# A change to a kernel

A Trainium2 kernel in raw Bass. Each change is traced through the code before it is run; then its result is given, and at the end why.

## The inputs

From the reference program:

~~~python
kernel_name = 'mk_adaln_d1_jaxref_r4_52f4b9'
_drawn_inputs = setup_inputs
def setup_inputs(seed: int=0):
    np.random.seed(seed)
    _w = jnp.asarray
    def _L0_attn_setup():
        import jax, jax.numpy as jnp
        import numpy as np
        EPS = 1e-15
        HEAD_DIM = 32
        PAD_VAL = 1.0
        key = jax.random.key(seed)
        k1, k2, k3, k4 = jax.random.split(key, 4)
        B, N, C = (2, 1024, 512)
        s = 1.0 / np.sqrt(C).astype(np.float32)
        x = jax.random.normal(k1, (B, N, C), jnp.float32)
        w_qkv = jax.random.normal(k2, (3 * C, C), jnp.float32) * s
        w_proj = jax.random.normal(k3, (C, C), jnp.float32) * s
        b_proj = jax.random.normal(k4, (C,), jnp.float32) * 0.01
        return {'x': x, 'w_qkv': w_qkv, 'w_proj': w_proj, 'b_proj': b_proj}
    _L0_attn_in = _L0_attn_setup()
    def _L0_ffn_setup():
        import jax, jax.numpy as jnp
        import numpy as np
        TOP_K = 2
        key = jax.random.key(seed)
        ks = jax.random.split(key, 4)
        G, S, F, E, H = (4, 512, 512, 8, 512)
        return {'x': jax.random.normal(ks[0], (G, S, F), dtype=jnp.float32), 'router_logits': jax.random.normal(ks[1], (F, E), dtype=jnp.float32) * 0.02, 'gating_einsum': jax.random.normal(ks[2], (E, 2, H, F), dtype=jnp.float32) * 0.02, 'linear': jax.random.normal(ks[3], (E, H, F), dtype=jnp.float32) * 0.02, 'per_expert_scale': jnp.ones((E,), dtype=jnp.float32), 'router_scale': jnp.ones((F,), dtype=jnp.float32)}
    _L0_ffn_in = _L0_ffn_setup()
    _L0_c = _w((lambda *s: np.random.randn(*s).astype(np.float32) * 0.05)(2, 512))
    _L0_wmod = _w((lambda *s: np.random.randn(*s).astype(np.float32) * 0.05)(512, 6 * 512) * 512 ** (-0.5))
    _d = {'L0_attn_x': _L0_attn_in['x'], 'L0_attn_w_qkv': _L0_attn_in['w_qkv'], 'L0_attn_w_proj': _L0_attn_in['w_proj'], 'L0_attn_b_proj': _L0_attn_in['b_proj'], 'L0_ffn_router_logits': _L0_ffn_in['router_logits'], 'L0_ffn_gating_einsum': _L0_ffn_in['gating_einsum'], 'L0_ffn_linear': _L0_ffn_in['linear'], 'L0_ffn_per_expert_scale': _L0_ffn_in['per_expert_scale'], 'L0_ffn_router_scale': _L0_ffn_in['router_scale'], 'L0_c': _L0_c, 'L0_wmod': _L0_wmod}
    _x0 = _d['L0_attn_x']
    _d['L0_attn_x'] = jax.random.normal(jax.random.fold_in(jax.random.key(seed), 1), (2, 4096, 512), dtype=_x0.dtype)
    del _x0
    return _d
def setup_inputs(seed=0):
    import zlib
    import numpy as np
    out = dict(_drawn_inputs(seed))
    spreads = {'L0_ffn_per_expert_scale': (1.0, 0.6), 'L0_ffn_router_scale': (1.0, 0.6)}
    factors = {'L0_attn_w_qkv': 8.0,
     'L0_attn_w_proj': 7.993,
     'L0_attn_b_proj': 8.0,
     'L0_ffn_router_logits': 6.807,
     'L0_ffn_gating_einsum': 5.853,
     'L0_ffn_linear': 5.858,
     'L0_c': 4.628,
     'L0_wmod': 4.646}
    for name, (base, spread) in spreads.items():
        noise = np.random.default_rng([zlib.crc32(name.encode()), seed]).standard_normal(out[name].shape)
        drawn = base * np.exp(spread * noise) if base else spread * noise
        out[name] = jnp.asarray(drawn.astype(out[name].dtype))
    for name, factor in factors.items():
        out[name] = (out[name] * factor).astype(out[name].dtype)
    return out
~~~

## The kernel

This version passes the check below. Parts that the changes do not touch are left out, as marked.

~~~python
from contextlib import ExitStack
import numpy as np
import concourse.bass as bass
from concourse import mybir
F32 = mybir.dt.float32
F32R = mybir.dt.float32r
BF16 = mybir.dt.bfloat16
I32 = mybir.dt.int32
U32 = mybir.dt.uint32
ALU = mybir.AluOpType
ACT = mybir.ActivationFunctionType
AX = mybir.AxisListType
P = 128
B, S, C = 2, 4096, 512
E, H = 8, 512
HEAD = 32
NT = B * S
FC = C // P
GT = 512
TPG = GT // P
NG = NT // GT
GPB = NG // B
HG = C // P
# ... lines 24 to 28 left out
EW = FC * 2 * H + (H // P) * C
DOWN = FC * 2 * H
QW = 1536
QPE = EW // QW
CAP = NT + P
ROW = 528
W_AT, TOK_AT = C, C + E
META = 12
ITEMS = (2 * NT + E * (P - 1)) // P
RING = 4
SCAT = 16 * 2 * TPG
PASSES = ((0, 0), (0, 1), (1, 0))
def at_least(eng, sem, value):
    if isinstance(value, int) and value <= 0:
        return
    eng.wait_ge(sem, value)
# ... lines 45 to 59 stand in the diff
    mod_d = nc.dram_tensor("mod_rows", (B, 6 * C), F32, kind="Internal").ap()
    xs = nc.dram_tensor("expert_rows", (E * CAP + P, ROW), F32, kind="Internal").ap()
    keep, ph1, ph2, ph3 = ExitStack(), ExitStack(), ExitStack(), ExitStack()
    def sb(stack, name, shape, dt, side=None):
        return stack.enter_context(nc.sbuf_tensor(name, shape, dt, side=side) if side else nc.sbuf_tensor(name, shape, dt))
    def sem(name):
        return keep.enter_context(nc.semaphore(name))
    bank = [keep.enter_context(nc.psum_tensor(f"bank{i}", [P, 512], F32)) for i in range(8)]
    ident = sb(keep, "ident", [P, P], F32)
    before = sb(keep, "before", [P, P], BF16)
# ... lines 70 to 72 left out
    iota_e = sb(keep, "iota_e", [P, E], F32)
    list_at = sb(keep, "list_at", [P, E], F32)
    lane = sb(keep, "lane", [P, 1], F32)
    item_no = sb(keep, "item_no", [P, ITEMS], F32)
    modcol = sb(keep, "modcol", [P, 2 * FC * B], F32)
    modbc = sb(keep, "modbc", [P, B, 4, C], F32)
    bproj = sb(keep, "bproj", [P, C], F32)
    gab = sb(keep, "gab", [P, B, C], F32)
    wproj_f = sb(keep, "wproj_f", [P, FC, C], F32)
    kv = sb(keep, "kv", [P, B, HG, VW], F32)
    rw = sb(keep, "rw", [P, FC, E], F32)
    rscale = sb(keep, "rscale", [P, FC], F32)
    pes_bc = sb(keep, "pes_bc", [P, E], F32)
# ... lines 86 to 91 stand in the diff
    xg = sb(ph1, "xg", [P, TPG, C], F32)
    hf = [sb(ph1, f"hf{i}", [P, FC, P], F32) for i in range(2)]
    h_t = [[sb(ph1, f"h_t{i}_{k}", [P, FC, GT], F32R) for k in ("hi", "lo")] for i in range(2)]
    k_sb = [sb(ph1, f"k_sb{i}", [P, C], F32) for i in range(2)]
# ... lines 96 to 107 left out
    ve = sb(ph1, "ve", [P, TPG], F32)
    lnv = sb(ph1, "lnv", [P, TPG], F32)
    y0 = sb(ph1, "y0", [P, TPG], F32)
    nt1 = sb(ph1, "nt1", [P, TPG], F32)
    nt2 = sb(ph1, "nt2", [P, TPG], F32)
# ... lines 113 to 126 left out
    x1 = sb(ph2, "x1", [P, TPG, C], F32)
    lnt = [sb(ph2, f"lnt{i}", [P, C], F32) for i in range(2)]
    rows = [sb(ph2, f"rows{i}", [P, TPG, ROW], F32) for i in range(2)]
    qb_spare = [rows[0][:, t, 0:C] for t in range(TPG)]
    h2t = sb(ph2, "h2t", [P, TPG, C], F32)
    sq_out = sb(ph2, "sq_out", [P, C], F32)
    lg_t = sb(ph2, "lg_t", [E, GT], F32)
    ss = sb(ph2, "ss", [P, TPG], F32)
    st2 = sb(ph2, "st2", [P, TPG, 6], F32)
# ... lines 136 to 152 stand in the diff
    ph2.close()
    wbuf = sb(ph3, "wbuf", [P, 2 * 2 * EW], F32R)
    xrow = [sb(ph3, f"xrow{i}", [P, ROW], F32) for i in range(RING)]
    x_t = [sb(ph3, f"x_t_{k}", [P, C], F32R) for k in ("hi", "lo")]
# ... lines 157 to 170 left out
    Y_B, H2_B, RB_B, D_B, R_B = bank[0:2], bank[2:4], bank[4:6], bank[6], bank[7]
# ... lines 172 to 177 left out
    s_passed = sem("waits_passed")
    s_id, s_vset, s_cexp, s_silu, s_modpe, s_modrow, s_colpe, s_col = (
        sem("ident_ready"), sem("vector_setup"), sem("c_exp_ready"), sem("silu_ready"), sem("mod_product"),
        sem("mod_row_ready"), sem("mod_col_turned"), sem("mod_col_ready"))
    s_gab = sem("gab_ready")
    s_hi, s_lo, s_elo = sem("split_hi"), sem("qkv_split_lo"), sem("expert_split_lo")
    s_var, s_seed, s_z, s_ln = sem("var_ready"), sem("rstd_seed"), sem("z_ready"), sem("ln1_step")
    s_T, s_hf, s_hhi, s_hlo = sem("z_turned"), sem("h_ready"), sem("h_hi_ready"), sem("h_lo_ready")
    s_q, s_qe = sem("q_done"), sem("q_taken")
    s_k, s_v, s_ke, s_ve, s_vk, s_kv = sem("k_done"), sem("v_done"), sem("k_taken"), sem("v_taken"), sem("kv_done"), sem("kv_added")
    s_aln = sem("scalar_ln_step")
    s_prep, s_kvm, s_kvt, s_kvte, s_mp, s_mf, s_mhi, s_mlo, s_sel = (
        sem("prep_step"), sem("sums_ready"), sem("sums_turned"), sem("turned_sums_taken"), sem("kvp_done"),
        sem("kvp_ready"), sem("kvp_hi_ready"), sem("kvp_lo_ready"), sem("sel_ready"))
    s_q2, s_x2, s_x1st, s_ksum = sem("q_back"), sem("x_back"), sem("x1_stored"), sem("ksum_ready")
    s_den, s_dene, s_aden, s_rec0, s_recstep, s_rec, s_rechi, s_reclo, s_rb, s_on = (
# ... lines 194 to 206 stand in the diff
    s_o, s_cur, s_gb0, s_gbr, s_or, s_add = sem("down_done"), sem("cur_ready"), sem("gb0_ready"), sem("gb_rows_step"), sem("out_rows_ready"), sem("rows_added")
    def wait_apart(eng, sem, value):
        at_least(eng, sem, value)
        if not isinstance(value, int):
            eng.sem_inc(s_passed, 1)
    def group_rows(t, g):
        return t[bass.ds(g * GT, GT), :].rearrange("(t p) c -> p t c", p=P)
    def has(g, ahead):
        return not isinstance(g, int) or g + ahead < NG
# ... lines 216 to 232 left out
    assert GPB == 8
    def phase1_over(eng):
        eng.wait_ge(s_kv, 2 * NG)
        eng.wait_ge(s_qst, 16 * NG)
        eng.wait_ge(s_wst, 32 * E * QPE)
# ... lines 238 to 248 stand in the diff
        sp.dma_start(c_sb[:, :], c_t).then_inc(s_c, 16)
        sp.dma_start(xg[:, :, :], group_rows(x, 0)).then_inc(s_x, 16)
        def load_wmod(m):
            if m in (2, 3):
# ... lines 253 to 282 left out
        def group1(g, par, last=False):
# ... lines 284 to 312 left out
        sp.wait_ge(s_padi, 1)
        sp.dma_start(out[NT:NT + P, :], padrow[:, 0:C]).then_inc(s_zst, 16)
        sp.wait_ge(s_padi, 2)
        sp.dma_start(xs[E * CAP:E * CAP + P, :], padrow[:, :]).then_inc(s_zst, 16)
        def group2(g, par):
# ... lines 318 to 321 left out
            sp.dma_start(group_rows(out, g), x1[:, :, :]).then_inc(s_x1st, 16)
            if more:
                load_x(g + 2, par)
        run_groups2(sp, group2)
# ... lines 326 to 335 stand in the diff
                sp.wait_ge(s_xt, i - RING + 1)
                wait_apart(sp, s_meta, i - RING + 1)
            r = sp.value_load(tables[0:1, 0, bass.ds(i, 1)], min_val=0, max_val=E * CAP)
            sp.dma_start(xrow[at][:, :], xs[bass.ds(r, P), :]).then_inc(s_xr[at], 16)
        def next_weights(i):
            e = sp.value_load(tables[0:1, 1, bass.ds(i, 1)], min_val=0, max_val=E - 1)
            e_after = sp.value_load(tables[0:1, 1, bass.ds(i + 1, 1)], min_val=0, max_val=E - 1)
            of_e = sp.value_load(tables[0:1, 2, bass.ds(i, 1)], min_val=0, max_val=ITEMS)
            def piece(q):
# ... lines 345 to 365 stand in the diff
            next_weights(i - RING)
        first = RING + 1
        with sp.Fori(0, (ITEMS - first) // RING) as j:
            for u in range(RING):
                step(first + RING * j + u, (first + u) % RING)
# ... lines 371 to 374 left out
        sp.wait_ge(s_add, 16 * ITEMS)
    @block.gpsimd
    def _(pool):
# ... lines 378 to 435 left out
        def low_on(g, par, j):
            pool.wait_ge(s_onhi, HG * g + j + 1)
            pool.tensor_tensor(on[par][1][:, j, :], onf[j % 2][:, :], f32(on[par][0][:, j, :]), ALU.subtract).then_inc(s_onlo, 1)
# ... lines 439 to 447 left out
        def number_rows(g, par):
            if not isinstance(g, int) or g:
                wait_apart(pool, s_rowm, 2 * g)
            pool.tensor_copy(rows[par][:, :, TOK_AT].bitcast(I32), tok_no[:, :]).then_inc(s_rowm, 1)
            wait_apart(pool, s_rowm, 2 * g + 1)
            pool.tensor_scalar(tok_no[:, :], tok_no[:, :], float(GT), None, ALU.add).then_inc(s_rowm, 1)
        def scatter(g, par):
            at_least(pool, s_scat, SCAT * g)
            pool.wait_ge(s_dest, g + 1)
            wait_apart(pool, s_rowm, 2 * g + 1)
            for t in range(TPG):
                for k in range(2):
# ... lines 460 to 471 stand in the diff
                low_on(g + 1, 1 - par, 3)
            if not isinstance(g, int) or g:
                scatter(g - 1, 1 - par)
            number_rows(g, par)
        add_bias(0, 0)
# ... lines 477 to 487 stand in the diff
            wait_apart(pool, s_add, 16 * i)
            pool.indirect_dma_start(out=out, out_offset=bass.IndirectOffsetOnAxis(cur_tok[:, 0:1], 0), in_=orow[:, :],
                                    in_offset=None, compute_op=ALU.add).then_inc(s_add, 16)
        item(0)
        with pool.Fori(1, ITEMS) as i:
            item(i)
        pool.wait_ge(s_add, 16 * ITEMS)
    @block.scalar
    def _(act):
# ... lines 497 to 499 left out
        def split_hi(turn, half, dst):
            act.wait_ge(s_raw[half], 16 * (turn + 1))
            act.activation(dst, raw[:, half, :], ACT.Copy).then_inc(s_hi, 1)
# ... lines 503 to 523 left out
        def group1(g, par, last=False):
# ... lines 525 to 565 left out
        def on_hi(g, par, j):
            act.wait_ge(s_on, HG * g + j + 1)
            at_least(act, s_y, TPG * (g - 1))
            act.activation(on[par][0][:, j, :], onf[j % 2][:, :], ACT.Copy).then_inc(s_onhi, 1)
# ... lines 570 to 577 left out
        def square(g, t, par):
            act.wait_ge(s_h2, TPG * g + t + 1)
            at_least(act, s_sq, TPG * g + t)
            if t == 0:
                at_least(act, s_var3, g)
            act.activation(sq_out[:, :], rows[par][:, t, 0:C], ACT.Square, accum_out=ss[:, t:t + 1]).then_inc(s_sq, 1)
        def h2t_copy(g, t):
            act.wait_ge(s_h2t, TPG * g + t + 1)
            act.activation(h2t[:, t, :], H2_B[t % 2][:, :], ACT.Copy).then_inc(s_h2te, 1)
# ... lines 587 to 590 left out
        def rms_seed(g):
# ... lines 592 to 595 left out
            act.activation(y3[:, :], ln3[:, :], ACT.Exp, scale=-0.5).then_inc(s_seed3, 1)
            aln3.end()
        def exps(g):
            act.wait_ge(s_dl, g + 1)
            act.activation(ex[:, :, :], dl[:, :, :], ACT.Exp).then_inc(s_ex, 1)
        def group2(g, par):
            before_it = not isinstance(g, int) or g > 0
            if before_it:
                rms_seed(g - 1)
# ... lines 605 to 625 stand in the diff
            square(g, 2, par)
            square(g, 3, par)
        for b in range(B):
# ... lines 629 to 673 left out
    def _(dve):
        tt, ts, stt = dve.tensor_tensor, dve.tensor_scalar, dve.scalar_tensor_tensor
        dve.memset(kv[:, :, :, :], 0.0).then_inc(s_kv, NG)
# ... lines 677 to 682 left out
        dve.wait_ge(s_cexp, 1)
        setup.did(ts(c_exp[:, :], c_exp[:, :], 1.0, None, ALU.add))
        setup.settle()
# ... lines 686 to 692 stand in the diff
            for t in range(TPG):
                lns.did(dve.bn_stats(st[:, t, :], xg[:, t, :]))
            lns.settle(wait_apart)
            for t in range(TPG):
                lns.did(dve.bn_aggr(mv[:, t, :], st[:, t, :]))
# ... lines 698 to 718 stand in the diff
            at_least(dve, s_hlo, TPG * g + t - 1)
            for f in range(FC):
                at = f * B + batch_of(g)
                last = ts(hf[t % 2][:, f, :], T_B[t % 2][:, f * P:(f + 1) * P], modcol[:, bass.ds(FC * B + at, 1)],
                          modcol[:, bass.ds(at, 1)], ALU.mult, ALU.add)
# ... lines 724 to 726 left out
            tt(h_t[par][1][:, :, t * P:(t + 1) * P], hf[t % 2][:, :, :], f32(h_t[par][0][:, :, t * P:(t + 1) * P]), ALU.subtract).then_inc(s_hlo, 1)
        def split_lo(turn, half, hi, lo):
            dve.wait_ge(s_hi, 2 * turn + half + 1)
            dve.wait_ge(s_raw[half], 16 * (turn + 1))
            tt(lo, raw[:, half, :], f32(hi), ALU.subtract).then_inc(s_lo, 1)
# ... lines 732 to 760 left out
        def group1(g, par, last=False):
# ... lines 762 to 789 left out
        mask = headmask[:, :].unsqueeze(1).to_broadcast([P, HG, P])
# ... lines 791 to 811 left out
        def rec_lo(g):
            dve.wait_ge(s_rechi, g + 1)
            tt(rec_hl[1][:, :], rec[:, :], f32(rec_hl[0][:, :]), ALU.subtract).then_inc(s_reclo, 1)
        def divide(g, par, j):
            dve.wait_ge(s_rb, HG * g + j + 1)
            at_least(dve, s_onlo, HG * g + j - 1)
            tt(onf[j % 2][:, :], RB_B[j % 2][:, :], qb[par][:, j, :], ALU.mult).then_inc(s_on, 1)
        ksum_of(0)
        for b in range(B):
            for a in range(HG):
                dve.wait_ge(s_mp, HG * b + a + 1)
                at_least(dve, s_mlo, HG * (b - 1) + a + 1)
                tt(qb_spare[a][:, :], M_B[a][:, :], modbc[:, b, 0, :], ALU.mult).then_inc(s_mf, 1)
            for a in range(HG):
                dve.wait_ge(s_mhi, HG * b + a + 1)
                tt(kvp[1][:, b, a, :], qb_spare[a][:, :], f32(kvp[0][:, b, a, :]), ALU.subtract).then_inc(s_mlo, 1)
# ... lines 828 to 974 stand in the diff
            its.did(ins)
            its.settle()
        dve.wait_ge(s_ranku, NG)
        dve.wait_ge(s_padi, 2)
        ts(pad_to[:, :], next_row[:, :], lane[:, 0:1], None, ALU.add).then_inc(s_padi, 1)
        step(tt(cnt[:, :], next_row[:, :], list_at[:, :], ALU.subtract))
        step(ts(cnti[:, :], cnt[:, :], 1.0, float(P - 1), ALU.max, ALU.add))
        step(ts(ntli[:, :], cnti[:, :], P.bit_length() - 1, None, ALU.arith_shift_right))
        step(dve.tensor_copy(ntl[:, :], ntli[:, :]))
# ... lines 984 to 1006 stand in the diff
            dve.wait_ge(s_xthi, i + 1)
            at_least(dve, s_u, i)
            tt(x_t[1][:, :], XT_B[:, :], f32(x_t[0][:, :]), ALU.subtract).then_inc(s_xtlo, 1)
        def keep_meta(i, at):
            dve.wait_ge(s_xr[at], 16 * ((i // RING if isinstance(i, int) else i >> 2) + 1))
            dve.tensor_copy(meta[at][:, :], xrow[at][:, W_AT:W_AT + META]).then_inc(s_meta, 1)
        def glu(i):
# ... lines 1014 to 1016 left out
            tt(hact[:, :], U_B[:, :], gact[:, :], ALU.mult).then_inc(s_h, 1)
        def act_lo(i):
            dve.wait_ge(s_hthi, i + 1)
            tt(act_t[1][:, :], HT_B[:, :], f32(act_t[0][:, :]), ALU.subtract).then_inc(s_htlo, 1)
# ... lines 1021 to 1054 left out
    def _(pe):
# ... lines 1056 to 1070 left out
        def turn(g, t):
# ... lines 1072 to 1094 left out
        def group1(g, par, last=False):
# ... lines 1096 to 1176 left out
        def turn_h2(g, par, t):
            pe.wait_ge(s_h2, TPG * g + t + 1)
            at_least(pe, s_h2te, TPG * g + t - 1)
            for f in range(FC):
                last = pe.transpose(H2_B[t % 2][:, f * P:(f + 1) * P], rows[par][:, t, f * P:(f + 1) * P], ident[:, :])
            last.then_inc(s_h2t, 1)
        def logits(g):
            pe.wait_ge(s_h2te, TPG * (g + 1))
            pe.wait_ge(s_dene, min(g + 3, NG) if isinstance(g, int) else g + 3)
            for f in range(FC):
                last = mm(D_B[0:E, :], rw[:, f, :], h2t[:, :, f * P:(f + 1) * P], start=(f == 0), stop=(f == FC - 1))
            last.then_inc(s_lgp, 1)
        def turn_logits(g):
            pe.wait_ge(s_lgt, g + 1)
            wait_apart(pe, s_ranku, g)
            for t in range(TPG):
                last = pe.transpose(R_B[:, t * E:(t + 1) * E], lg_t[:, t * P:(t + 1) * P], ident[0:E, 0:E])
            last.then_inc(s_lg, 1)
        def group2(g, par):
            before_it = not isinstance(g, int) or g > 0
            project(g, par, 0)
            if before_it:
# ... lines 1199 to 1218 stand in the diff
            if has(g, 2):
                denominators(g + 2, par)
        run_groups2(pe, group2)
        for t in range(TPG):
            turn_h2(NG - 1, 1, t)
# ... lines 1224 to 1229 left out
        def weights(e, at):
            base = pe.snap((e & 1) * (2 * EW), min_val=0, max_val=2 * EW)
            return lambda k, f: wbuf[:, bass.ds(base + (at(f) // QW * 2 * QW + k * QW + at(f) % QW), 512)]
        def turn_rows(i, at):
            pe.wait_ge(s_xr[at], 16 * ((i // RING if isinstance(i, int) else i >> 2) + 1))
# ... lines 1235 to 1302 left out
~~~

## The check

Each version is built for the chip and then run in the instruction-level simulator with its race detector on. The run must end, and the outputs must be finite and agree with the reference within bounds. A version can fail by a data race, a semaphore race, a deadlock, NaN or inf, wrong values, a read of memory that it has not written, or a refusal by the build. The simulator fills memory that was never written with NaN and refuses most reads of bytes that still belong to an earlier tile.

## Change 1, to the kernel above

~~~diff
--- before.py
+++ after.py
@@ -45,15 +45,18 @@
 class Steps:
     def __init__(self, eng, sem, each):
         self.eng, self.sem, self.each = eng, sem, each
-    def begin(self, turn):
-        self.base, self.n = turn * self.each, 0
-    def did(self, ins):
+    def begin(self, turn, missing=0):
+        self.base, self.n, self.at = turn * self.each - missing, 0, {}
+    def did(self, ins, name=None):
         self.n += 1
+        self.at[name] = self.n
         ins.then_inc(self.sem, 1)
+    def after(self, name, wait=at_least):
+        wait(self.eng, self.sem, self.base + self.at[name])
     def settle(self, wait=at_least):
         wait(self.eng, self.sem, self.base + self.n)
-    def end(self):
-        assert self.n == self.each, (self.n, self.each)
+    def end(self, missing=0):
+        assert self.n == self.each - missing, (self.n, self.each)
 def build(nc, x, c_t, wmod, wqkv, wproj, b_proj, r_w, r_scale, pes, moe_w, out):
     qd = nc.dram_tensor("q_rows", (NG * P, FC * GT), F32, kind="Internal").ap()
     wd = nc.dram_tensor("expert_split", (E * QPE * P, 2 * QW), F32, kind="Internal").ap()
@@ -86,6 +89,8 @@
     next_row = sb(keep, "next_row", [P, E], F32)
     tok_no = sb(keep, "tok_no", [P, TPG], F32)
     tables = sb(keep, "tables", [P, 3, ITEMS], I32)
+    padrow = sb(keep, "padrow", [P, ROW], F32)
+    pad_to = sb(keep, "pad_to", [P, E], U32)
     wq = [sb(ph1, f"wq_{k}", [P, 3 * FC * C], F32R) for k in ("hi", "lo")]
     raw = sb(ph1, "raw", [P, 2, QW], F32)
     sp_hl = [sb(ph1, f"split_{k}", [P, QW], F32R) for k in ("hi", "lo")]
@@ -136,17 +141,16 @@
     mv2 = sb(ph2, "mv2", [P, TPG, 2], F32)
     ve2, ln2, y2, na2, nb2, rstd2 = (sb(ph2, f"ln2_{i}", [P, TPG], F32) for i in range(6))
     ve3, ln3, y3, na3, nb3, rs3 = (sb(ph2, f"rms_{i}", [P, TPG], F32) for i in range(6))
-    lg, mx, oh0, oh1, mk, dl, ex, pr, ip, wts, pos = (sb(ph2, f"route_{i}", [P, TPG, E], F32) for i in range(11))
+    lg, mx, dl, ex, em, ip, wts, pos = (sb(ph2, f"route_{i}", [P, TPG, E], F32) for i in range(8))
+    oh = sb(ph2, "oh", [P, 2, TPG, E], F32)
     chosen = sb(ph2, "chosen", [P, 2, TPG, E], F32)
     destf = sb(ph2, "destf", [P, 2, TPG], F32)
     ix = sb(ph2, "ix", [P, TPG, E], U32)
-    ixf = sb(ph2, "ixf", [P, TPG, 2], F32)
+    ixf = sb(ph2, "ixf", [P, 2, TPG], F32)
     mkb = sb(ph2, "mkb", [P, TPG, E], BF16)
     se, rse, rn, rng, rrn = (sb(ph2, f"sum_{i}", [P, TPG], F32) for i in range(5))
     dest = [sb(ph2, f"dest{i}", [P, 2, TPG], U32) for i in range(2)]
-    padrow = sb(ph2, "padrow", [P, ROW], F32)
-    pad_to = sb(ph2, "pad_to", [P, E], U32)
-    cnt, ntl, cend, dlt = (sb(ph2, f"cnt_{i}", [P, E], F32) for i in range(4))
+    cnt, ntl, cend = (sb(ph2, f"cnt_{i}", [P, E], F32) for i in range(3))
     cnti = sb(ph2, "cnti", [P, E], I32)
     ntli = sb(ph2, "ntli", [P, E], I32)
     it_e, it_r, it_t, it_k = (sb(ph2, f"it_{i}", [P, ITEMS], F32) for i in range(4))
@@ -194,13 +198,13 @@
         sem("den_done"), sem("den_taken"), sem("scalar_den_step"), sem("recip_seed"), sem("recip_step"), sem("recip_ready"),
         sem("recip_hi_ready"), sem("recip_lo_ready"), sem("recip_spread"), sem("on_ready"))
     s_onhi, s_onlo, s_y, s_xb, s_x1 = sem("on_hi_ready"), sem("on_lo_ready"), sem("proj_done"), sem("xb_ready"), sem("x1_ready")
-    s_ln2, s_var2, s_seed2, s_aln2 = sem("ln2_step"), sem("var2_ready"), sem("rstd2_seed"), sem("scalar_ln2_step")
+    s_step2, s_var2, s_seed2, s_aln2 = sem("vector_step2"), sem("var2_ready"), sem("rstd2_seed"), sem("scalar_ln2_step")
     s_h2, s_sq, s_h2t, s_h2te = sem("h2_ready"), sem("sq_ready"), sem("h2_turned"), sem("h2t_ready")
     s_lgp, s_lgt, s_lg = sem("logits_done"), sem("logits_taken"), sem("logits_turned")
     s_var3, s_seed3, s_aln3, s_ex, s_dl = sem("rms_ready"), sem("rms_seed"), sem("scalar_rms_step"), sem("exp_ready"), sem("logits_less_max")
-    s_r1, s_r2, s_mk, s_rank, s_ranku = sem("route_step"), sem("place_step"), sem("mask_ready"), sem("rank_done"), sem("rank_taken")
+    s_mk, s_rank, s_ranku = sem("mask_ready"), sem("rank_done"), sem("rank_taken")
     s_rowm, s_free, s_dest, s_scat = sem("row_numbers"), sem("rows_free"), sem("dest_ready"), sem("rows_scattered")
-    s_it, s_pad, s_padi = sem("item_step"), sem("pads_scattered"), sem("pad_rows_ready")
+    s_it, s_pad0, s_pad, s_padi = sem("item_step"), sem("first_pads_scattered"), sem("pads_scattered"), sem("pad_rows_ready")
     s_w, s_xt, s_xthi, s_xtlo, s_meta = sem("weights_loaded"), sem("x_turned"), sem("x_hi_ready"), sem("x_lo_ready"), sem("meta_kept")
     s_xr = [sem(f"rows{i}_loaded") for i in range(RING)]
     s_g, s_u, s_ga, s_h, s_ht, s_hthi, s_htlo = sem("gate_done"), sem("up_done"), sem("gelu_ready"), sem("act_ready"), sem("act_turned"), sem("act_hi_ready"), sem("act_lo_ready")
@@ -238,11 +242,11 @@
         eng.wait_ge(s_gab, B)
     def phase2_over(eng):
         eng.wait_ge(s_scat, SCAT * NG)
-        eng.wait_ge(s_pad, 16 * E)
+        eng.wait_ge(s_pad0, 16)
         eng.wait_ge(s_x1st, 16 * NG)
         eng.wait_ge(s_zst, 32)
         eng.wait_ge(s_it, ITEM_STEPS)
-    ITEM_STEPS = 42 + 2 * (E - 1) + 2
+    ITEM_STEPS = 5 + E - 1 + 11
     block = keep.enter_context(nc.Block())
     @block.sync
     def _(sp):
@@ -326,10 +330,11 @@
         def load_piece(e, half, q):
             sp.dma_start(f32(wbuf[:, bass.ds(half * 2 * EW + q * 2 * QW, 2 * QW)]),
                          wd[bass.ds((e * QPE + q) * P, P), :]).then_inc(s_w, 16)
-        def load_weights(e, half):
-            for q in range(QPE):
-                load_piece(e, half, q)
-        load_weights(0, 0)
+        for q in range(QPE // 2):
+            load_piece(0, 0, q)
+        sp.wait_ge(s_scat, SCAT * (NG - 1))
+        for q in range(QPE // 2, QPE):
+            load_piece(0, 0, q)
         phase2_over(sp)
         def load_rows(i, at):
             if not isinstance(i, int) or i >= RING:
@@ -345,21 +350,26 @@
                 wait_apart(sp, s_w, 16 * QPE * (e + 1))
                 wait_apart(sp, s_o, i)
                 nxt = sp.value_load(tables[0:1, 1, bass.ds(i, 1)], min_val=0, max_val=E - 2) + 1
-                if q is None:
-                    q = sp.value_load(tables[0:1, 2, bass.ds(i, 1)], min_val=0, max_val=QPE - 1)
                 load_piece(nxt, nxt & 1, q)
             with sp.If(e > 0):
                 with sp.If(e < E - 1):
-                    with sp.If(of_e < QPE):
-                        piece(None)
-                    with sp.If(e_after > e):
-                        for q in range(1, QPE):
-                            with sp.If(of_e < q):
+                    with sp.If(of_e < 1):
+                        for q in range(QPE // 2):
+                            piece(q)
+                        with sp.If(e_after > e):
+                            for q in range(QPE // 2, QPE):
                                 piece(q)
-        for i in range(RING):
+                    with sp.If(of_e > 0):
+                        with sp.If(of_e < 2):
+                            for q in range(QPE // 2, QPE):
+                                piece(q)
+        load_rows(0, 0)
+        sp.wait_ge(s_pad, 16 * (E - 1))
+        for i in range(1, RING):
             load_rows(i, i)
         sp.wait_ge(s_w, 16 * QPE)
-        load_weights(1, 1)
+        for q in range(QPE):
+            load_piece(1, 1, q)
         load_rows(RING, 0)
         def step(i, at):
             load_rows(i, at)
@@ -460,12 +470,11 @@
                     pool.indirect_dma_start(out=xs, out_offset=bass.IndirectOffsetOnAxis(dest[par][:, k, t:t + 1], 0),
                                             in_=rows[par][:, t, :], in_offset=None).then_inc(s_scat, 16)
         def group2(g, par):
-            if has(g, 1):
-                low_on(g + 1, 1 - par, 0)
             if not isinstance(g, int) or g >= 2:
                 pool.wait_ge(s_scat, SCAT * (g - 1))
                 pool.sem_inc(s_free, 1)
             if has(g, 1):
+                low_on(g + 1, 1 - par, 0)
                 low_on(g + 1, 1 - par, 1)
                 add_bias(g + 1, 1 - par)
                 low_on(g + 1, 1 - par, 2)
@@ -477,11 +486,14 @@
         for j in range(HG):
             low_on(0, 0, j)
         run_groups2(pool, group2)
+        pool.wait_ge(s_padi, 3)
+        def pad(e):
+            return pool.indirect_dma_start(out=xs, out_offset=bass.IndirectOffsetOnAxis(pad_to[:, e:e + 1], 0),
+                                           in_=padrow[:, :], in_offset=None)
+        pad(0).then_inc(s_pad0, 16)
         scatter(NG - 1, 1)
-        pool.wait_ge(s_padi, 3)
-        for e in range(E):
-            pool.indirect_dma_start(out=xs, out_offset=bass.IndirectOffsetOnAxis(pad_to[:, e:e + 1], 0),
-                                    in_=padrow[:, :], in_offset=None).then_inc(s_pad, 16)
+        for e in range(1, E):
+            pad(e).then_inc(s_pad, 16)
         phase2_over(pool)
         def item(i):
             pool.wait_ge(s_or, i + 1)
@@ -605,21 +617,25 @@
             if has(g, 1):
                 rec_hi(g + 1)
             if before_it:
-                for t in range(TPG):
-                    h2t_copy(g - 1, t)
+                h2t_copy(g - 1, 0)
+                h2t_copy(g - 1, 1)
+            if has(g, 1):
+                on_hi(g + 1, 1 - par, 0)
             seed2(g, 0)
             if has(g, 1):
-                on_hi(g + 1, 1 - par, 0)
                 on_hi(g + 1, 1 - par, 1)
+            if before_it:
+                h2t_copy(g - 1, 2)
+                h2t_copy(g - 1, 3)
             square(g, 0, par)
+            square(g, 1, par)
             if before_it:
                 logits_out(g - 1)
-            square(g, 1, par)
-            if before_it:
-                exps(g - 1)
             if has(g, 1):
                 on_hi(g + 1, 1 - par, 2)
                 on_hi(g + 1, 1 - par, 3)
+            if before_it:
+                exps(g - 1)
             seed2(g, 1)
             if has(g, 2):
                 den_out(g + 2)
@@ -686,7 +702,7 @@
         setup.did(dve.reciprocal(c_exp[:, :], c_exp[:, :]))
         setup.settle()
         tt(silu_c[:, :], c_sb[:, :], c_exp[:, :], ALU.mult).then_inc(s_silu, 1)
-        lns = Steps(dve, s_ln, 2 * TPG + 4)
+        lns = Steps(dve, s_ln, 2 * TPG + 3)
         def stats1(g):
             lns.begin(g)
             dve.wait_ge(s_x, 16 * (g + 1))
@@ -698,21 +714,16 @@
             lns.settle()
             ts(ve[:, :], mv[:, :, 1], LN_EPS, None, ALU.add).then_inc(s_var, 1)
             dve.wait_ge(s_seed, g + 1)
-            newton(lns, y0[:, :], ve[:, :], nt1[:, :], nt2[:, :], None)
+            newton(lns, y0[:, :], ve[:, :], nt1[:, :], nt2[:, :])
             for t in range(TPG):
                 ts(xg[:, t, :], xg[:, t, :], mv[:, t, 0:1], nt2[:, t:t + 1], ALU.subtract, ALU.mult).then_inc(s_z, 1)
             lns.end()
-        def newton(steps, y, v, a, res, factor):
+        def newton(steps, y, v, a, res):
             steps.did(tt(a, y, y, ALU.mult))
             steps.settle()
-            steps.did(tt(a, a, v, ALU.mult))
+            steps.did(stt(a, a, -0.5, v, ALU.mult, ALU.mult))
             steps.settle()
-            steps.did(ts(a, a, -0.5, 1.5, ALU.mult, ALU.add))
-            steps.settle()
-            if factor is None:
-                steps.did(tt(res, y, a, ALU.mult))
-            else:
-                steps.did(stt(res, y, factor, a, ALU.mult, ALU.mult))
+            steps.did(stt(res, a, 1.5, y, ALU.add, ALU.mult))
             steps.settle()
         def turn1(g, t, par):
             dve.wait_ge(s_T, TPG * g + t + 1)
@@ -828,147 +839,266 @@
             if b == 0:
                 recip(0)
                 ksum_of(1)
-        l2 = Steps(dve, s_ln2, 2 * TPG + 2 * 4 + TPG)
+        NORM_STEPS, ROUTE_STEPS = 3 * TPG + 2 * 3, 20
+        turn = Steps(dve, s_step2, NORM_STEPS + ROUTE_STEPS)
+        def per_row(ap):
+            return ap.unsqueeze(2).to_broadcast([P, TPG, E])
+        def per_expert(ap):
+            return ap.unsqueeze(1).to_broadcast([P, TPG, E])
         def residual(g, t, par):
             dve.wait_ge(s_y, TPG * g + t + 1)
             dve.wait_ge(s_xb, TPG * g + t + 1)
             if t == 0:
                 at_least(dve, s_x1st, 16 * g)
             tt(x1[:, t, :], Y_B[t % 2][:, :], xb[par][:, t, :], ALU.add).then_inc(s_x1, 1)
+        def sums(g, t):
             dve.wait_ge(s_x1, TPG * g + t + 1)
-            l2.did(dve.bn_stats(st2[:, t, :], x1[:, t, :]))
-            l2.settle(wait_apart)
-            l2.did(dve.bn_aggr(mv2[:, t, :], st2[:, t, :]))
-        def var2(g, half):
-            h = slice(2 * half, 2 * half + 2)
-            l2.settle()
+            turn.did(dve.bn_stats(st2[:, t, :], x1[:, t, :]), f"sums{t}")
+        def moments(t):
+            turn.after(f"sums{t}", wait_apart)
+            turn.did(dve.bn_aggr(mv2[:, t, :], st2[:, t, :]), f"moments{t}")
+        def halves(half):
+            return slice(2 * half, 2 * half + 2)
+        def var2(half):
+            h = halves(half)
+            turn.after(f"moments{2 * half + 1}")
             ts(ve2[:, h], mv2[:, h, 1], LN_EPS, None, ALU.add).then_inc(s_var2, 1)
-        def rstd2_of(g, half):
-            h = slice(2 * half, 2 * half + 2)
+        def seed_squared(g, half):
+            h = halves(half)
             dve.wait_ge(s_seed2, 2 * g + half + 1)
-            newton(l2, y2[:, h], ve2[:, h], na2[:, h], rstd2[:, h], None)
-        def norm2(g, t, par):
-            dve.wait_ge(s_free, g + 1)
+            turn.did(tt(na2[:, h], y2[:, h], y2[:, h], ALU.mult), f"yy{half}")
+        def seed_error(half):
+            h = halves(half)
+            turn.after(f"yy{half}")
+            turn.did(stt(na2[:, h], na2[:, h], -0.5, ve2[:, h], ALU.mult, ALU.mult), f"vyy{half}")
+        def rstd2_of(half):
+            h = halves(half)
+            turn.after(f"vyy{half}")
+            turn.did(stt(rstd2[:, h], na2[:, h], 1.5, y2[:, h], ALU.add, ALU.mult), f"rstd{half}")
+        def mod_row_of(g, k):
             b = batch_of(g)
-            def bc(k):
-                return modbc[:, b, k, :] if isinstance(b, int) else modbc[:, bass.ds(b, 1), k, :].rearrange("p a n -> p (a n)")
+            return modbc[:, b, k, :] if isinstance(b, int) else modbc[:, bass.ds(b, 1), k, :].rearrange("p a n -> p (a n)")
+        def centred(g, t):
             at_least(dve, s_h2, TPG * g + t - 1)
-            l2.did(stt(lnt[t % 2][:, :], x1[:, t, :], mv2[:, t, 0:1], bc(2), ALU.subtract, ALU.mult))
-            l2.settle()
-            stt(rows[par][:, t, 0:C], lnt[t % 2][:, :], rstd2[:, t:t + 1], bc(1), ALU.mult, ALU.add).then_inc(s_h2, 1)
-        r1 = Steps(dve, s_r1, 4 + 1 + 2 * TPG + 4 + 10)
-        r2 = Steps(dve, s_r2, 4)
-        def per_row(ap):
-            return ap.unsqueeze(2).to_broadcast([P, TPG, E])
-        def per_expert(ap):
-            return ap.unsqueeze(1).to_broadcast([P, TPG, E])
+            if t % 2 == 0:
+                turn.after(f"moments{t + 1}")
+            turn.did(stt(lnt[t % 2][:, :], x1[:, t, :], mv2[:, t, 0:1], mod_row_of(g, 2), ALU.subtract, ALU.mult), f"centred{t}")
+        def normed(g, t, par):
+            if t == 0:
+                dve.wait_ge(s_free, g + 1)
+            turn.after(f"centred{t}")
+            if t % 2 == 0:
+                turn.after(f"rstd{t // 2}")
+            stt(rows[par][:, t, 0:C], lnt[t % 2][:, :], rstd2[:, t:t + 1], mod_row_of(g, 1), ALU.mult, ALU.add).then_inc(s_h2, 1)
         def rms_var(g):
-            r1.begin(g)
             dve.wait_ge(s_sq, TPG * (g + 1))
             ts(ve3[:, :], ss[:, :], 1.0 / C, RMS_EPS, ALU.mult, ALU.add).then_inc(s_var3, 1)
-        def choose(g):
+        def rms_seed_squared(g):
             dve.wait_ge(s_seed3, g + 1)
-            newton(r1, y3[:, :], ve3[:, :], na3[:, :], rs3[:, :], float(np.float32(C) ** np.float32(-0.5)))
+            turn.did(tt(na3[:, :], y3[:, :], y3[:, :], ALU.mult), "yy_rms")
+        def rms_seed_error():
+            turn.after("yy_rms")
+            turn.did(stt(na3[:, :], na3[:, :], -0.5, ve3[:, :], ALU.mult, ALU.mult), "vyy_rms")
+        def rms():
+            turn.after("vyy_rms")
+            turn.did(stt(rs3[:, :], na3[:, :], 1.5, y3[:, :], ALU.add, ALU.mult), "rms")
+        def logits(g):
             dve.wait_ge(s_lg, g + 1)
-            r1.did(tt(lg[:, :, :], R_B[:, 0:TPG * E].rearrange("p (t e) -> p t e", e=E), per_row(rs3[:, :]), ALU.mult))
-            r1.settle(wait_apart)
+            turn.after("rms")
+            turn.did(stt(lg[:, :, :], R_B[:, 0:TPG * E].rearrange("p (t e) -> p t e", e=E), float(np.float32(C) ** np.float32(-0.5)),
+                       per_row(rs3[:, :]), ALU.mult, ALU.mult), "logits")
+        def largest():
+            turn.after("logits", wait_apart)
             for t in range(TPG):
-                r1.did(dve.max(mx[:, t, :], lg[:, t, :]))
-            r1.settle()
+                last = dve.max(mx[:, t, :], lg[:, t, :])
+            turn.did(last, "largest")
+        def less_max():
+            turn.after("largest")
             tt(dl[:, :, :], lg[:, :, :], mx[:, :, 0:1].to_broadcast([P, TPG, E]), ALU.subtract).then_inc(s_dl, 1)
+        def where_largest():
             for t in range(TPG):
-                r1.did(dve.max_index(ix[:, t, :], mx[:, t, :], lg[:, t, :]))
-            r1.settle()
-            r1.did(dve.tensor_copy(ixf[:, :, :], ix[:, :, 0:2]))
-            r1.settle()
-            r1.did(tt(oh0[:, :, :], per_expert(iota_e[:, :]), ixf[:, :, 0:1].to_broadcast([P, TPG, E]), ALU.is_equal))
-            r1.did(tt(oh1[:, :, :], per_expert(iota_e[:, :]), ixf[:, :, 1:2].to_broadcast([P, TPG, E]), ALU.is_equal))
-            r1.settle()
-            tt(mkb[:, :, :], oh0[:, :, :], oh1[:, :, :], ALU.add).then_inc(s_mk, 1)
-            r1.did(tt(mk[:, :, :], oh0[:, :, :], oh1[:, :, :], ALU.add))
-        def weigh(g, par):
+                last = dve.max_index(ix[:, t, :], mx[:, t, :], lg[:, t, :])
+            turn.did(last, "where")
+        def chosen_two():
+            turn.after("where")
+            turn.did(dve.tensor_copy(ixf[:, :, :], ix[:, :, 0:2].rearrange("p t k -> p k t")), "two")
+        def one_hot():
+            turn.after("two")
+            turn.did(tt(oh[:, :, :, :], iota_e[:, :].unsqueeze(1).unsqueeze(1).to_broadcast([P, 2, TPG, E]),
+                      ixf[:, :, :].unsqueeze(3).to_broadcast([P, 2, TPG, E]), ALU.is_equal), "one_hot")
+        def mask():
+            turn.after("one_hot")
+            tt(mkb[:, :, :], oh[:, 0, :, :], oh[:, 1, :, :], ALU.add).then_inc(s_mk, 1)
+        def exp_sum(g):
             dve.wait_ge(s_ex, g + 1)
-            r1.did(dve.tensor_reduce(se[:, :], ex[:, :, :], AX.X, ALU.add))
-            r1.settle()
-            r1.did(dve.reciprocal(rse[:, :], se[:, :]))
-            r1.settle()
-            r1.did(tt(pr[:, :, :], ex[:, :, :], per_row(rse[:, :]), ALU.mult))
-            r1.settle()
-            r1.did(tt(ip[:, :, :], pr[:, :, :], mk[:, :, :], ALU.mult))
-            r1.settle()
-            r1.did(dve.tensor_reduce(rn[:, :], ip[:, :, :], AX.X, ALU.add))
-            r1.settle()
-            r1.did(ts(rng[:, :], rn[:, :], 0.0, None, ALU.is_le))
-            r1.settle()
-            r1.did(tt(rng[:, :], rng[:, :], rn[:, :], ALU.add))
-            r1.settle()
-            r1.did(dve.reciprocal(rrn[:, :], rng[:, :]))
-            r1.settle()
-            r1.did(tt(wts[:, :, :], ip[:, :, :], per_row(rrn[:, :]), ALU.mult))
-            r1.settle()
-            dve.wait_ge(s_free, g + 1)
-            r1.did(tt(rows[par][:, :, W_AT:W_AT + E], wts[:, :, :], per_expert(pes_bc[:, :]), ALU.mult))
-            r1.end()
-        def place(g, par):
-            r2.begin(g)
+            turn.did(dve.tensor_reduce(se[:, :], ex[:, :, :], AX.X, ALU.add), "exp_sum")
+        def exp_chosen(g):
+            dve.wait_ge(s_mk, g + 1)
+            turn.did(tt(em[:, :, :], ex[:, :, :], mkb[:, :, :], ALU.mult), "exp_chosen")
+        def exp_sum_recip():
+            turn.after("exp_sum")
+            turn.did(dve.reciprocal(rse[:, :], se[:, :]), "exp_sum_recip")
+        def probs():
+            turn.after("exp_sum_recip")
+            turn.did(tt(ip[:, :, :], em[:, :, :], per_row(rse[:, :]), ALU.mult), "probs")
+        def renorm():
+            turn.after("probs")
+            turn.did(dve.tensor_reduce(rn[:, :], ip[:, :, :], AX.X, ALU.add), "renorm")
+        def scaled():
+            turn.did(tt(wts[:, :, :], ip[:, :, :], per_expert(pes_bc[:, :]), ALU.mult), "scaled")
+        def renorm_guard():
+            turn.after("renorm")
+            turn.did(stt(rng[:, :], rn[:, :], 0.0, rn[:, :], ALU.is_le, ALU.add), "guarded")
+        def renorm_recip():
+            turn.after("guarded")
+            turn.did(dve.reciprocal(rrn[:, :], rng[:, :]), "renorm_recip")
+        def weights(par):
+            turn.after("renorm_recip")
+            turn.did(tt(rows[par][:, :, W_AT:W_AT + E], wts[:, :, :], per_row(rrn[:, :]), ALU.mult), "weights")
+        def places(g):
             dve.wait_ge(s_rank, g + 1)
-            r2.did(tt(pos[:, :, :], R_B[:, TPG * E:2 * TPG * E].rearrange("p (t e) -> p t e", e=E), per_expert(next_row[:, :]), ALU.add))
-            r2.settle()
+            turn.did(tt(pos[:, :, :], R_B[:, TPG * E:2 * TPG * E].rearrange("p (t e) -> p t e", e=E), per_expert(next_row[:, :]), ALU.add), "places")
+        def next_places():
+            turn.after("places")
             tt(next_row[:, :], next_row[:, :], R_B[:, 2 * TPG * E:2 * TPG * E + E], ALU.add).then_inc(s_ranku, 1)
-            r2.did(tt(chosen[:, 0, :, :], pos[:, :, :], oh0[:, :, :], ALU.mult))
-            r2.did(tt(chosen[:, 1, :, :], pos[:, :, :], oh1[:, :, :], ALU.mult))
-            r2.settle()
-            r2.did(dve.tensor_reduce(destf[:, :, :], chosen[:, :, :, :], AX.X, ALU.add))
-            dve.wait_ge(s_free, g + 1)
-            dve.wait_ge(s_r1, r1.each * (g + 1))
-            r2.settle()
+        def places_chosen():
+            turn.after("places")
+            turn.did(tt(chosen[:, :, :, :], pos[:, :, :].unsqueeze(1).to_broadcast([P, 2, TPG, E]), oh[:, :, :, :], ALU.mult), "chosen")
+        def two_places():
+            turn.after("chosen")
+            turn.did(dve.tensor_reduce(destf[:, :, :], chosen[:, :, :, :], AX.X, ALU.add), "two_places")
+        def destinations(par):
+            turn.after("two_places")
             dve.tensor_copy(dest[par][:, :, :], destf[:, :, :]).then_inc(s_dest, 1)
-            r2.end()
         def group2(g, par):
-            before_it = not isinstance(g, int) or g > 0
-            l2.begin(g)
-            if before_it:
+            router = not isinstance(g, int) or g > 0
+            last = not has(g, 1)
+            turn.begin(g, ROUTE_STEPS if router else 0)
+            if router:
                 rms_var(g - 1)
-            if has(g, 1):
+            if not last:
                 rec_lo(g + 1)
             if has(g, 2):
                 ksum_of(g + 2)
             residual(g, 0, par)
+            if router:
+                rms_seed_squared(g - 1)
+            sums(g, 0)
+            if router:
+                rms_seed_error()
             residual(g, 1, par)
-            var2(g, 0)
-            if has(g, 1):
+            moments(0)
+            sums(g, 1)
+            if router:
+                rms()
+            if not last:
                 divide(g + 1, 1 - par, 0)
+            moments(1)
+            if not last:
                 divide(g + 1, 1 - par, 1)
-            rstd2_of(g, 0)
-            norm2(g, 0, par)
-            norm2(g, 1, par)
+            var2(0)
+            centred(g, 0)
+            seed_squared(g, 0)
+            centred(g, 1)
+            seed_error(0)
             residual(g, 2, par)
-            if before_it:
-                choose(g - 1)
-            if has(g, 1):
+            rstd2_of(0)
+            sums(g, 2)
+            normed(g, 0, par)
+            moments(2)
+            normed(g, 1, par)
+            if router:
+                logits(g - 1)
+            if not last:
                 divide(g + 1, 1 - par, 2)
+            if router:
+                largest()
+            if not last:
                 divide(g + 1, 1 - par, 3)
+            if router:
+                less_max()
+                where_largest()
+                chosen_two()
+                one_hot()
+                mask()
             residual(g, 3, par)
-            var2(g, 1)
-            if before_it:
-                weigh(g - 1, 1 - par)
-            rstd2_of(g, 1)
-            if before_it:
-                place(g - 1, 1 - par)
-            norm2(g, 2, par)
-            norm2(g, 3, par)
+            if router and not last:
+                exp_sum(g - 1)
+            sums(g, 3)
+            if router and not last:
+                exp_chosen(g - 1)
+                exp_sum_recip()
+            moments(3)
+            if router and not last:
+                probs()
+            var2(1)
+            centred(g, 2)
+            if router:
+                places(g - 1)
+            seed_squared(g, 1)
+            if router and not last:
+                renorm()
+            centred(g, 3)
+            seed_error(1)
+            if router:
+                places_chosen()
+            if router and not last:
+                renorm_guard()
+                scaled()
+            rstd2_of(1)
+            if router:
+                two_places()
+            if router and not last:
+                renorm_recip()
+            normed(g, 2, par)
+            if router:
+                next_places()
+            if router and last:
+                exp_sum(g - 1)
+                exp_chosen(g - 1)
+            normed(g, 3, par)
+            if router and last:
+                finish_weights()
+            if router:
+                weights(1 - par)
+                destinations(1 - par)
             if has(g, 2):
                 recip(g + 2)
-            l2.end()
+            turn.end(0 if router else ROUTE_STEPS)
+        def finish_weights():
+            exp_sum_recip()
+            probs()
+            renorm()
+            scaled()
+            renorm_guard()
+            renorm_recip()
         rec_lo(0)
         for j in range(HG):
             divide(0, 0, j)
         recip(1)
         run_groups2(dve, group2)
+        turn.begin(NG, ROUTE_STEPS)
         rms_var(NG - 1)
-        choose(NG - 1)
-        weigh(NG - 1, 1)
-        place(NG - 1, 1)
+        rms_seed_squared(NG - 1)
+        rms_seed_error()
+        rms()
+        logits(NG - 1)
+        largest()
+        less_max()
+        where_largest()
+        chosen_two()
+        one_hot()
+        mask()
+        exp_sum(NG - 1)
+        exp_chosen(NG - 1)
+        finish_weights()
+        weights(1)
+        places(NG - 1)
+        next_places()
+        places_chosen()
+        two_places()
+        destinations(1)
+        turn.end(NORM_STEPS)
         its = Steps(dve, s_it, ITEM_STEPS)
         its.begin(0)
         def step(ins):
@@ -984,23 +1114,21 @@
         step(dve.tensor_copy(cend[:, :], ntl[:, :]))
         for e in range(1, E):
             step(tt(cend[:, e:e + 1], cend[:, e - 1:e], ntl[:, e:e + 1], ALU.add))
-        step(ts(dlt[:, :], ntl[:, :], -float(P), float(CAP), ALU.mult, ALU.add))
-        step(ts(it_r[:, :], item_no[:, :], float(P), None, ALU.mult))
-        step(ts(it_e[:, :], item_no[:, :], 0.0, None, ALU.mult))
-        step(dve.tensor_copy(it_k[:, :], item_no[:, :]))
-        for e in range(E - 1):
-            step(stt(it_e[:, :], item_no[:, :], cend[:, e:e + 1], it_e[:, :], ALU.is_ge, ALU.add))
-            step(ts(it_t[:, :], item_no[:, :], cend[:, e:e + 1], dlt[:, e:e + 1], ALU.is_ge, ALU.mult))
-            step(tt(it_r[:, :], it_r[:, :], it_t[:, :], ALU.add))
-            step(ts(it_t[:, :], item_no[:, :], cend[:, e:e + 1], ntl[:, e:e + 1], ALU.is_ge, ALU.mult))
-            step(tt(it_k[:, :], it_k[:, :], it_t[:, :], ALU.subtract))
-        step(ts(it_t[:, :], item_no[:, :], cend[:, E - 1:E], None, ALU.is_lt))
-        step(ts(it_r[:, :], it_r[:, :], -float(E * CAP), None, ALU.add))
-        step(tt(it_r[:, :], it_r[:, :], it_t[:, :], ALU.mult))
-        step(ts(it_r[:, :], it_r[:, :], float(E * CAP), None, ALU.add))
-        step(dve.tensor_copy(tables[:, 0, :], it_r[:, :]))
-        step(dve.tensor_copy(tables[:, 1, :], it_e[:, :]))
-        step(dve.tensor_copy(tables[:, 2, :], it_k[:, :]))
+        lies = [h2t[:, 0:2, :].rearrange("p a n -> p (a n)")[:, 0:ITEMS * (E - 1)].rearrange("p (i e) -> p i e", e=E - 1),
+                h2t[:, 2:4, :].rearrange("p a n -> p (a n)")[:, 0:ITEMS * (E - 1)].rearrange("p (i e) -> p i e", e=E - 1)]
+        def all_experts(ap):
+            return ap[:, 0:E - 1].unsqueeze(1).to_broadcast([P, ITEMS, E - 1])
+        step(tt(lies[0], item_no[:, :].unsqueeze(2).to_broadcast([P, ITEMS, E - 1]), all_experts(cend[:, :]), ALU.is_ge))
+        its.did(dve.tensor_reduce(it_e[:, :], lies[0], AX.X, ALU.add))
+        step(tt(lies[1], lies[0], all_experts(ntl[:, :]), ALU.mult))
+        step(dve.tensor_reduce(it_t[:, :], lies[1], AX.X, ALU.add))
+        step(tt(it_k[:, :], item_no[:, :], it_t[:, :], ALU.subtract))
+        step(ts(it_r[:, :], it_e[:, :], float(CAP), -float(E * CAP), ALU.mult, ALU.add))
+        step(stt(it_r[:, :], it_k[:, :], float(P), it_r[:, :], ALU.mult, ALU.add))
+        step(stt(it_r[:, :], item_no[:, :], cend[:, E - 1:E], it_r[:, :], ALU.is_lt, ALU.mult))
+        step(ts(tables[:, 0, :], it_r[:, :], float(E * CAP), None, ALU.add))
+        its.did(dve.tensor_copy(tables[:, 1, :], it_e[:, :]))
+        its.did(dve.tensor_copy(tables[:, 2, :], it_k[:, :]))
         its.end()
         phase2_over(dve)
         def x_lo(i):
@@ -1199,20 +1327,20 @@
                 turn_h2(g - 1, 1 - par, 0)
                 turn_h2(g - 1, 1 - par, 1)
             project(g, par, 1)
-            if before_it:
-                turn_h2(g - 1, 1 - par, 2)
-                turn_h2(g - 1, 1 - par, 3)
             if has(g, 1):
                 spread(g + 1, 0)
                 spread(g + 1, 1)
             if before_it:
-                logits(g - 1)
+                turn_h2(g - 1, 1 - par, 2)
+                turn_h2(g - 1, 1 - par, 3)
             project(g, par, 2)
             if before_it:
-                turn_logits(g - 1)
+                logits(g - 1)
             if has(g, 1):
                 spread(g + 1, 2)
                 spread(g + 1, 3)
+            if before_it:
+                turn_logits(g - 1)
             project(g, par, 3)
             if before_it:
                 rank(g - 1)
~~~

### Trace

1. The diff in order:
- `Steps` gains named steps, `after` and `missing`.
- `padrow` and `pad_to` move to `keep`. Route tiles are regrouped, with `oh` [P,2,4,8] and `ixf` [P,2,4].
- `s_step2` replaces `s_ln2`, `s_r1` and `s_r2`. `s_pad0` covers pad 0 and `s_pad` the other seven.
- `ITEM_STEPS` is now 5+7+11 = 23.
- SP splits the first weight load, reads item 0 before the other pads land, and fetches expert pieces in two pairs.
- Pool moves `low_on(..., 0)` behind the scatter wait, and issues pad 0 before the last scatter.
- ScalarE and PE reorder router work.
- VectorE shortens `newton`, interleaves norm and router, and builds item tables in `h2t`.

2. Step arithmetic. Norm: 4 sums, 4 moments, 4 centred and 2×3 rstd = 18. Router: yy, vyy, rms, logits, largest, where, two, one_hot (8), nine from exp_sum to weights, then places, chosen, two_places = 20. `each` is 38. Turn 0 has `begin(0, 0)`, base 0, 18 increments and `end(20)`. Turn 1 has base 38-20 = 18, turn 8 has 284, turn 15 has 550, ending at 588. The tail has `begin(16, 20)`, base 588, 20 increments and `end(18)`. All asserts hold and no wait is off by a turn. `lns` has 4+4+3 = 11, matching `2 * TPG + 3`.

3. Does a single increment on the last `dve.max` or `dve.max_index` cover all four? The Trainium skill's TensorE page calls the DVE queue strict FIFO, but its VectorE page says that AWS's compiler treats a same-engine read-after-write as needing a semaphore. Here the semaphore rides the last of four in order. The unchanged `hf` loop likewise keeps `last = ts(hf...)` for four writes; its increment line is left out. `after("largest")` precedes `less_max`, `after("where")` precedes the copy, and each set of four is waited for.

4. Read-after-write inside a turn:
- `centred(0)` waits for moments1, later than moments0. `centred(1)` inherits that. `centred(2)` waits for moments3.
- `normed(t)` waits for centred t, and for rstd at t = 0 and 2.
- `probs` reads `em` and `rse`; exp_chosen is numbered before exp_sum_recip, which is waited for.
- `scaled` reads `ip` after `renorm` waited for probs.
- `weights` waits for renorm_recip, numbered after `scaled` in both orders.
- `exp_chosen` reads `mkb` behind `wait_ge(s_mk, g + 1)`.
- `places` reads `next_row`, written one turn earlier with `s_ranku`. PE's `turn_logits` waits for that count and its `s_lg` is waited for by `logits`, so the chain holds.

5. Overwrites. `lnt[t % 2]` keeps the `s_h2` wait on t-2. `oh` is rewritten after the previous chosen step, which two_places waited for. `mkb` is rewritten after PE's previous rank (`s_rank` waited for) and after exp_chosen (covered before probs). `rstd2` halves are rewritten after `centred(g,1)` saw `s_h2` at 4g. `dl` follows the previous `s_ex`. None is open.

6. Scatter inputs. `destinations` waits only for two_places, although `weights` is issued just before it and has a larger number. May `s_dest` rise while rows[...] weights are unfinished? The increment sits on the `tensor_copy` behind `weights` on one FIFO engine. It is the same one-increment-for-several-writes form as step 3, so Pool's `wait_ge(s_dest, g + 1)` covers both if completion follows issue. Removing the `s_free` waits is covered by `normed(g-1, 0)`, which waited `s_free >= g` on this engine.

7. Deadlock, middle turn g = 8:
- PE does project 0, turns 0 and 1, project 1, then spreads 0 and 1. VectorE gets residuals 0 and 1 and divides 0 and 1, ahead of `seed_squared(0)`. ScalarE does `on_hi` 0 and `seed2(0)`.
- `normed` 0 needs `s_free` 9; Pool waits there for scatters through group 6, issued in its turn 7.
- Squares 0 and 1 need normed 0 and 1, which precede VectorE `logits`. `logits_out` then feeds PE `turn_logits`, behind spreads 2 and 3, which need only divides 0 and 1.
- Divide 3 needs `low_on` 1, hence `on_hi` 1, which is early. `on_hi` 2 and 3 precede `exps`, and their divides precede `less_max`.
- `mask` precedes residual 3, and PE's project 3 precedes rank. No cycle appears. Turn 15 drops spreads and divides. The ScalarE and PE tails are left out.

8. PSUM bank 7. Rank writes it after `s_mk`, behind the logits read. `turn_logits` writes it after `s_ranku`, behind places and next_places. PE and VectorE do not meet there. Logits on bank 6 still wait for `s_dene`.

9. Operands. `oh`, `chosen` and their broadcasts have three free dimensions; the Trainium skill describes tensor_tensor as three 3-D patterns, with partitions carried separately. The logits `stt` has one PSUM input, as the PSUM page allows. bf16 `mkb` holds exact 0 or 1.

10. Item tables. ITEMS = 17400 // 128 = 135, and 135×7 = 945 fits 1024 floats. `h2t` was last read by PE logits(15), before `s_lg` 16. Does the early `wbuf` half overlap `h2t`? Its ph2 offset relative to ph3 is not moved by the change, and the passing code loaded that same half while PE could still read `h2t`, so they are disjoint. Values: it_e·CAP - E·CAP + 128·it_k, gated, plus E·CAP, equals the former row. Seventh-expert overflow items give E·CAP. All steps settle except independent ones, totalling 23.

11. Pads. `pad_to` comes after `s_ranku` 16, so pad 0 writes rows at or above the final count and misses scatter(15). Item 0 is always expert 0, rows 0 to 127, covered by `s_scat` 2048 and `s_pad0` 16. Pads 1 to 7 write other lists. Does DRAM checking object? SP's unchanged write of `xs[E * CAP:...]` also runs beside Pool's scatters on disjoint rows. Items 1 onward wait for `s_pad` 112. Pads still in flight read `padrow` and `pad_to`, now in `keep`, so ph3 cannot overwrite them.

12. Weights. Pieces 0 and 1, then `s_scat` 1920 (scatters 0 to 14, which need nothing later from SP), then 2 and 3. Later: of_e 0 loads 0 and 1, plus 2 and 3 when the expert has one item; of_e 1 loads 2 and 3. Each piece is loaded once. `s_o >= i` frees the half of e-1, and `s_w >= 64(e+1)` is first met with only expert e outstanding.

13. Names. `def mask()` rebinds VectorE's `mask = headmask...`. A later-called closure such as `ksum_of` would see the function if it used that name. Its body is left out; shape [P, HG, P] fits the one-time masking of `kv` better. Also `newton` lost an argument, and hidden callers are not visible. `keep` grows 2144 bytes; the ph1 total cannot be formed.

14. Weighing: no printed line gives a race, hang or wrong value. The riskiest new access is SP's read of item 0 beside pads 1 to 7, closed by disjoint lists and the `s_pad0` wait. What remains is the hidden `mask` use, ph1 space and in-order credit on VectorE. The forecast is a pass.

Verdict before the run: it passes the check (chance of passing: 78 in 100).

### Result

The version passed the check.

## Why change 1 passed

A near version failed with a data race:

~~~text
RaceCondition: Single-core race (core 0)
READ(route_4) without proper synchronization with prior op WRITE(route_4) which is DVE instruction #808, but this READ is only synchronized with DVE instructions through #807.
Prior Instruction I-5738 : DVE TensorTensor wait:S[mask_ready]>=1 out=[dt.float32@route_4_set:[[32, 128], [1, 32]]] in=[dt.float32@route_3_set:[[32, 128], [1, 32]], dt.bfloat16@mkb_set:[[32, 128], [1, 32]]] op=AluOpType.mult  update:S[vector_step2]++1
[cut]
~~~

From that version to this one:

~~~diff
--- before.py
+++ after.py
@@ -1027,6 +1027,6 @@
             sums(g, 3)
             if router and not last:
+                exp_chosen(g - 1)
                 exp_sum_recip()
-                exp_chosen(g - 1)
             moments(3)
             if router and not last:
~~~

The norm and router steps of VectorE's phase 2 share one counter, `s_step2`, and `after(name)` waits only for `self.base + self.at[name]`. It therefore covers the named step and everything numbered before it, nothing later.

`probs` reads `em` and `rse`, yet its only wait is `turn.after("exp_sum_recip")`. That also covers `em` because group2 calls `exp_chosen(g - 1)` directly before `exp_sum_recip()`. In the tail and in the last turn, `exp_chosen` likewise precedes `finish_weights()`.

The near version called `exp_sum_recip()` first. Its write of `em` is the message's write: `em` is the fifth of the `route_` tiles, `route_4`, and inputs `route_3` (`ex`) and `mkb`, with `mask_ready` at 1, fit `exp_chosen(0)`. It was instruction #808, while the read was covered only through #807, one increment short. The printed part of the message does not name the reader, but the only printed read of `em` is in `probs`. `moments(3)` lies between but waits only for `sums3`, which is earlier.

The rule that decides is the code's counter arithmetic together with the message. The Trainium skill's VectorE page agrees that FIFO issue does not make a same-engine read-after-write safe. It also measured that one intervening DVE op removed the stale read, and `bn_aggr` intervenes here, so harm on a chip from the near version is unclear (not run).

The trace in hindsight. The forecast was right, and step 4 decided it: "exp_chosen is numbered before exp_sum_recip, which is waited for" is exactly the order that the near version breaks. Step 14 ranked the read of item 0 beside the pads as the riskiest access; the near run shows that the `em` wait also had no slack.

Recounted and holding: `each` 38, bases 18, 284, 550 and 588, 23 item steps, 135 items and 945 floats, waits 1920, 2048 and 112, and 2144 bytes. 

Step 13 rested on left-out lines for the rebinding of `mask`, for callers of `newton` and for ph1 space. Step 7 left the ScalarE and PE tails open. Step 10 inferred disjointness from the earlier load. The pass, of build and simulator together, settles these for the check.

To carry over. When several steps share one counter and a wait names only one of them, check for each operand read that its writer is numbered at or before the named step, on every path that reorders the calls.
